# A change to a kernel

A Trainium2 kernel in raw Bass. Each change is traced through the code before it is run; then its result is given, and at the end why.

## The inputs

From the reference program:

~~~python
kernel_name = 'mk_decoder_preln_d2_seqx_r8_9543f6'
~~~

The reference program's inputs, by name, type and shape:

~~~text
x: float32 [8, 128, 256]
ctx_2048: float32 [8, 128, 256]
itok_BxS_0_1023: int32 [8, 128]
L0_attn_w_query: float32 [256, 2048]
L0_attn_wkv_a: float32 [256, 128]
L0_attn_wkv_b: float32 [64, 3072]
L0_attn_kv_norm_w: float32 [64]
L0_attn_out_proj_w: float32 [2048, 256]
L0_xattn_W_kvc: float32 [256, 64]
L0_xattn_W_dq: float32 [256, 96]
L0_xattn_W_uq: float32 [96, 2048]
L0_xattn_W_qr: float32 [96, 1024]
L0_xattn_W_uk: float32 [64, 2048]
L0_xattn_W_kr: float32 [64, 64]
L0_xattn_W_uv: float32 [64, 2048]
L0_xattn_W_o: float32 [2048, 256]
L0_ffn_gate_w: float32 [32, 256]
L0_ffn_gate_b: float32 [32]
L0_ffn_w_gate: float32 [32, 256, 128]
L0_ffn_b_gate: float32 [32, 128]
L0_ffn_w_up: float32 [32, 256, 128]
L0_ffn_b_up: float32 [32, 128]
L0_ffn_w_down: float32 [32, 128, 256]
L0_ffn_b_down: float32 [32, 256]
L1_attn_norm_w: float32 [256]
L1_attn_in_proj_w: float32 [1024, 256]
L1_attn_conv_w: float32 [512, 1, 4]
L1_attn_conv_b: float32 [512]
L1_attn_x_proj_w: float32 [33, 512]
L1_attn_dt_w: float32 [512, 1]
L1_attn_dt_b: float32 [512]
L1_attn_A_log: float32 [512, 16]
L1_attn_D_param: float32 [512]
L1_attn_out_proj_w: float32 [256, 512]
L1_xattn_w: float32 [256]
L1_xattn_u: float32 [256]
L1_ffn_w1: float32 [1024, 256]
L1_ffn_w2: float32 [256, 1024]
~~~

## The kernel

This version passes the check below. Parts that the changes do not touch are left out, as marked.

~~~python
import concourse.bass as bass
from concourse import mybir
from contextlib import ExitStack
fp32 = mybir.dt.float32
bf16 = mybir.dt.bfloat16
i32 = mybir.dt.int32
u32 = mybir.dt.uint32
ALU = mybir.AluOpType
ACT = mybir.ActivationFunctionType
AX = mybir.AxisListType
P = 128
NB = 8
D = 256
DC = D // P
# ... lines 15 to 23 left out
I = 128
# ... lines 25 to 38 left out
        self.eng, self.sem, self.base, self.n = eng, sem, 0, 0
# ... lines 40 to 48 left out
        self.before, self.per = self.n, per
# ... lines 50 to 53 left out
def decoder(nc, a, out):
    ctx = ExitStack()
    with ctx:
# ... lines 57 to 60 left out
        ps = ctx.enter_context(nc.psum_tensor("ps", [P, 8, 512], fp32))
# ... lines 62 to 76 left out
        ident = view(at, P); at += P
# ... lines 78 to 87 left out
        stats = view(at, NB * 6, "p (b k) -> p b k", b=NB); at += NB * 6
# ... lines 89 to 91 left out
        rstd, both = scales[:, 0], scales[:, 1]
# ... lines 93 to 137 left out
        class Norm:
            def __init__(self, tag, parts=((0, NB),), banks=(0, 1)):
                self.parts, self.banks = parts, banks
                self.stats_in = sem(tag + "_stats_in")
# ... lines 142 to 146 left out
            def dve_stats(self, eng, b):
                eng.bn_stats(stats[:, b, :], x[:, b, :]).then_inc(self.stats_in, 1)
            def dve_variance(self, eng, k=0):
                eng.wait_ge(self.stats_in, self.parts[k][1])
                for b in range(*self.parts[k]):
                    eng.bn_aggr(mv[:, b, :], stats[:, b, :]).then_inc(self.var_ready, 1)
            def dve_begin(self, eng, k):
                for b in range(*self.parts[k]):
                    self.dve_stats(eng, b)
# ... lines 156 to 162 left out
            def dve(self, eng, begun=False):
                if not begun:
                    for b in range(NB):
                        self.dve_stats(eng, b)
# ... lines 167 to 169 left out
            def pool_half(self, eng, k):
                first, end = self.parts[k]
                some = slice(first, end)
                eng.wait_ge(self.var_ready, end)
                eng.tensor_scalar(var_eps[:, some], mv[:, some, 1], LN_EPS, None, ALU.add).then_inc(self.rstd_ready, 1)
                eng.wait_ge(self.rstd_ready, 2 * k + 1)
                eng.tensor_tensor(rstd[:, some], var_eps[:, some], neg_half.to_broadcast([P, end - first]),
# ... lines 177 to 180 left out
            def pool_inverse_rms(self, eng, k, step, ms, dst):
# ... lines 182 to 187 left out
                eng.tensor_scalar(ms[:, some], ms[:, some], 1e-24 / D, None, ALU.max).then_inc(step, 1)
# ... lines 189 to 191 left out
            def pe(self, eng, tiles=(0, NB)):
                for b in range(*tiles):
# ... lines 194 to 196 left out
                    for c in range(DC):
                        at = (b % 2) * D + c * P
                        t = eng.transpose(ps[:, self.banks[(b // 2) % 2], at:at + P], h[:, b, c * P:(c + 1) * P], ident)
                    if b % 2:
                        t.then_inc(self.hT_done, 1)
            def act(self, eng, scale=None, pairs=(0, NB // 2), into=None):
                for k in range(*pairs):
                    eng.wait_ge(self.hT_done, k + 1)
                    src = ps[:, self.banks[k % 2], :].rearrange("p (b c t) -> p c b t", b=2, c=DC)
                    dst = hT[:, :, k * D:(k + 1) * D].rearrange("p c (b t) -> p c b t", b=2)
                    if into:
                        for c in range(DC):
                            t = eng.activation(into[c][:, 2 * k:2 * k + 2, 1:], src[:, c], ACT.Copy)
                        t.then_inc(self.hT_ready, 1)
                    elif scale is None:
                        eng.activation(dst, src, ACT.Copy).then_inc(self.hT_ready, 1)
                    else:
                        for c in range(DC):
                            t = eng.activation(dst[:, c], src[:, c], ACT.Copy, scale=scale[:, c:c + 1])
# ... lines 216 to 240 left out
        def pe_key_tokens(eng, L, K, bank, latents):
            eng.wait_ge(K.latent, latents)
            eng.wait_ge(K.rotated, 2)
            for b in range(NB):
                t = eng.transpose(ps[:, bank, b * R:(b + 1) * R], L["key"][0:R, 0, b * P:(b + 1) * P], ident[0:R, 0:R])
# ... lines 246 to 265 left out
        def act_key_latent(eng, L, K, half):
            eng.wait_ge(K.raw, half + 1)
            raw = ps[0:R, K.banks[half], :]
            eng.activation(L["key"][0:R, 0, half_of[half]], raw, ACT.Copy).then_inc(K.latent, 1)
            eng.activation(L["key"][R:P, 1, half_of[half]], raw, ACT.Copy).then_inc(K.latent, 1)
# ... lines 271 to 277 left out
        def act_key_place(eng, L, K, half, latent=False):
            ts = half_of[half]
            eng.wait_ge(K.rotated, half + 1)
            eng.activation(L["key"][0:R, 1, ts], L["key"][R:P, 0, ts], ACT.Copy).then_inc(K.placed, 1)
            if latent:
                eng.wait_ge(K.latent, half + 1)
                eng.activation(L["key"][R:P, 1, ts], L["key"][0:R, 0, ts], ACT.Copy).then_inc(K.placed, 1)
        def act_key_tokens(eng, L, K, bank):
            eng.wait_ge(K.tok_done, 1)
            eng.activation(L["kvn"], ps[:, bank, :].rearrange("p (b r) -> p b r", b=NB), ACT.Copy).then_inc(K.tok, 1)
# ... lines 288 to 307 left out
        def pe_vo(eng, name, m, bank):
            for pair in range(2):
                for e in range(2):
                    head = 4 * m + 2 * pair + e
                    t = eng.matmul(ps[e * R:(e + 1) * R, bank, pair * D:(pair + 1) * D],
# ... lines 313 to 316 left out
        with nc.Block() as block:
# ... lines 318 to 347 left out
            def _(eng):
                eng.memset(ident, 0.0).then_inc(s_const, 1)
# ... lines 350 to 353 left out
                eng.affine_select(out=ident, in_=ident, compare_op=ALU.not_equal, fill=1.0, base=0,
# ... lines 355 to 364 left out
                eng.tensor_copy(ident_b, ident).then_inc(s_const, 1)
# ... lines 366 to 404 left out
            def _(eng):
                for half in range(2):
                    act_key_latent(eng, LX, keysX, half)
                def absorbed(c):
                    eng.wait_ge(absA_done, c + 1)
                    dst = LA["wq"][:, c].rearrange("p (q e) m -> p q (e m)", e=2)
                    for e in range(2):
                        eng.activation(dst[:, :, 192 * e:192 * e + R], ps[:, 2 + e, :].rearrange("p (q r) -> p q r", r=R),
                                       ACT.Copy).then_inc(absA_ready, 1)
# ... lines 414 to 424 left out
                for g in range(2):
                    eng.wait_ge(absX_done, g + 1)
                    for e in range(2):
                        dst = LX["wq"][0:QC, 0, 8 * g:8 * g + 8].rearrange("p (q e) m -> p q (e m)", e=2)
                        src = ps[0:QC, ABSX_BANK[g], :].rearrange("p (q e r) -> p q e r", q=4, e=2)
                        t = eng.activation(dst[:, :, 192 * e:192 * e + R], src[:, :, e], ACT.Copy)
                    t.then_inc(absX_ready, 1)
                for n in (0, 2):
                    dst, src = vo_pair("A", n, VO_BANK[n])
                    eng.wait_ge(vo_done, n + 1)
                    eng.activation(dst, src, ACT.Copy).then_inc(vo_out["act"], 1)
# ... lines 436 to 523 left out
        hd = nc.dram_tensor("tokens", (T, D), fp32).ap()
        ys = nc.dram_tensor("expert_out", (RUNS * P, D), fp32).ap()
        wdn = view(A0, 8192, "p (e m) -> p e m", e=E)
        bias_gu = view(A0 + 10240, 2 * E, "p (e k) -> p e k", k=2)
        bias_dn = view(A0 + 10304, D)
# ... lines 529 to 534 left out
        stats_in, var_ready, eps_ready, rstd_ready = sem("stats_in"), sem("var_ready"), sem("eps_ready"), sem("rstd_ready")
# ... lines 536 to 540 left out
        with nc.Block() as block:
# ... lines 542 to 558 left out
            def _(eng):
# ... lines 560 to 581 left out
                def turn_probs(i):
# ... lines 583 to 585 left out
                    for j in range(GH):
                        t = eng.transpose(ps[:, 4, j * P:(j + 1) * P], pr[:, i % 3, j, :], ident)
# ... lines 588 to 597 left out
                def output(i):
# ... lines 599 to 602 left out
                    for j in range(GH // 2):
                        t = eng.matmul(ps[:, BANK_O[name], 0:D], uT[:, i % 2, j, :],
# ... lines 605 to 607 left out
                def turn_norm(name, b, i):
# ... lines 609 to 613 left out
                    for c in range(DC):
                        t = eng.transpose(ps[:, 4, c * P:(c + 1) * P], h[:, b, c * P:(c + 1) * P], ident)
# ... lines 616 to 664 left out
            def _(eng):
# ... lines 666 to 695 left out
                def residual(name, b):
                    n = end_no[name, b]
                    eng.wait_ge(o_done, last_of[name, b] + 1)
                    eng.tensor_tensor(x[:, b], x[:, b], ps[:, BANK_O[name], 0:D], ALU.add).then_inc(res_ready, 1)
                    eng.wait_ge(res_ready, n + 1)
                    eng.bn_stats(stats[:, b, :], x[:, b, :]).then_inc(stats_in, 1)
                    eng.wait_ge(stats_in, n + 1)
                    eng.bn_aggr(mv[:, b, :], stats[:, b, :]).then_inc(var_ready, 1)
# ... lines 704 to 748 left out
            def _(eng):
# ... lines 750 to 759 left out
                def probs(i):
# ... lines 761 to 763 left out
                    eng.activation(prT[:, i % 2].rearrange("p a e t -> p (a e t)"), ps[:, 4, :],
                                   ACT.Copy).then_inc(prT_ready, 1)
                def mixed(i):
# ... lines 767 to 769 left out
                    eng.activation(uT[:, i % 2], ps[:, 5, 0:2 * P].rearrange("p (a s) -> p a s", a=2),
                                   ACT.Copy).then_inc(uT_ready, 1)
                for t in range(SPAN + 1):
# ... lines 773 to 776 left out
                    if t < 4:
                        dst, src = vo_pair("X", t, BANK_O["X"])
                        eng.wait_ge(voX_done, t + 1)
                        eng.activation(dst, src, ACT.Copy).then_inc(voX_out, 1)
                    if t in turn_at:
                        name, b = turn_at[t]
                        eng.wait_ge(hT_done, end_no[name, b] + 1)
                        eng.activation(hT[:, :, b * P:(b + 1) * P], ps[:, 4, 0:D].rearrange("p (c t) -> p c t", c=DC),
                                       ACT.Copy).then_inc(hT_ready, 1)
                    if t in after_at:
                        name, b = after_at[t]
                        if name == "A":
                            eng.wait_ge(small_done, end_no[name, b] + 1)
                            eng.activation(LX["qc"][0:QC, b * P:(b + 1) * P], ps[0:QC, 4, 0:P], ACT.Copy).then_inc(small_ready, 1)
# ... lines 791 to 856 left out
        with nc.Block() as block:
# ... lines 858 to 909 left out
            def _(eng):
# ... lines 911 to 913 left out
                for k in range(2):
                    ns = slice(HM * k, HM * (k + 1))
                    eng.wait_ge(blk_ready, k + 1)
                    eng.activation(id_blk[:, 0, ns], at_blk[:, ns], ACT.Copy, scale=iotaT).then_inc(id_ready, 1)
                    for b in range(NB // 2 * k, NB // 2 * (k + 1)):
                        ns = slice(b * TOPK, (b + 1) * TOPK)
                        eng.activation(id_blk[:, 1, ns], at_blk[:, ns], ACT.Copy, scale=float(b)).then_inc(id_ready, 1)
            @block.tensor
            def _(eng):
# ... lines 923 to 931 left out
                eng.matmul(ps[0:1, 7, 0:NBLK], owner, ident[:, 0:NBLK], start=True, stop=True).then_inc(map_done, 1)
# ... lines 933 to 959 left out
        with nc.Block() as block:
# ... lines 961 to 985 left out
            def _(eng):
                def turn(s):
# ... lines 988 to 991 left out
                    for c in range(DC):
                        t = eng.transpose(ps[:, d, c * P:(c + 1) * P], xin[:, u, c * P:(c + 1) * P], ident)
# ... lines 994 to 1007 left out
                def down(s):
# ... lines 1009 to 1013 left out
                    eng.matmul(ps[:, 6 + d, 0:D], act_[:, d], wdn[:, bass.ds(e, 1), :].rearrange("p a m -> p (a m)"),
# ... lines 1015 to 1021 left out
                for g in range(2):
                    t = eng.transpose(ps[:, 4, g * P:(g + 1) * P],
                                      spread[:, 4 * g:4 * g + 4].rearrange("p b e -> p (b e)"), ident)
# ... lines 1025 to 1037 left out
            def _(eng):
                def tokens(s):
# ... lines 1040 to 1043 left out
                    eng.activation(xinT[:, d], ps[:, d, 0:D].rearrange("p (c t) -> p c t", c=DC),
                                   ACT.Copy).then_inc(xT_ready, 1)
# ... lines 1046 to 1051 left out
                def rows(s):
# ... lines 1053 to 1056 left out
                    eng.activation(yout[:, u], ps[:, 6 + s % 2, 0:D], ACT.Copy).then_inc(y_ready, 1)
                e_a = eng.alloc_register("e_a")
                def up_weights(s):
# ... lines 1060 to 1063 left out
                    eng.activation(wcur[:, s % 2, :, I:2 * I],
                                   wgu[:, :, bass.ds(e, 1), I:2 * I].rearrange("p c a m -> p c (a m)"),
                                   ACT.Copy).then_inc(wu_ready, 1)
# ... lines 1067 to 1073 left out
                eng.activation(weightT, ps[:, 4, 0:2 * P].rearrange("p (g t) -> p g t", g=2), ACT.Copy).then_inc(wT_ready, 1)
# ... lines 1075 to 1141 left out
        HALVES = ((0, NB // 2), (NB // 2, NB))
# ... lines 1143 to 1237 left out
        def out_project(eng, b, tiles):
            for c in tiles:
                t = eng.matmul(ps[:, OUT_BANK[b], 0:D], yg[:, c, b * P:(b + 1) * P], w_out[:, c, :],
                               start=c == 0, stop=c == CT - 1)
            return t
        with nc.Block() as block:
# ... lines 1244 to 1256 left out
            def _(eng):
# ... lines 1258 to 1277 left out
                for b in range(NB):
                    rows = slice((b % 4) * E, (b % 4 + 1) * E)
                    t = eng.matmul(ps[:, b, 0:D], weightT[rows, b // 4], bias_dn[rows],
# ... lines 1281 to 1310 left out
                for b in range(NB):
                    t = eng.transpose(ps[:, 7, b * E:(b + 1) * E], bcf[2 * E:3 * E, b * P:(b + 1) * P],
                                      ident[2 * E:3 * E, 2 * E:3 * E])
                t.then_inc(btok_done, 1)
                def turn_dtu(c):
# ... lines 1316 to 1322 left out
                    for b in range(NB):
                        at = (b % 4) * P
                        t = eng.transpose(ps[:, r + b // 4, at:at + P], dtu[:, c, b * P:(b + 1) * P], ident)
                    t.then_inc(dtuT_done, 1)
                def dBu_in(s):
# ... lines 1328 to 1337 left out
                    for b in range(NB):
                        at = (b % 4) * P
                        t = eng.transpose(psD[d][:, b // 4, at:at + P], sT[:, j % 2, b, k * P:(k + 1) * P], ident)
# ... lines 1341 to 1349 left out
                def y_sum(s):
# ... lines 1351 to 1357 left out
                    for r in range(2):
                        t = eng.matmul(ps[:, 2 * k + r, :], ident, half(hC[s % 4], r), start=False, stop=n == ST - 1)
# ... lines 1360 to 1384 left out
            def _(eng):
                eng.wait_ge(id3_ready, 1)
                eng.activation(sel[0:3 * E], id3[0:3 * E].unsqueeze(2).to_broadcast([3 * E, E, P]), ACT.Copy).then_inc(sel_ready, 1)
# ... lines 1388 to 1393 left out
                for j in range(KCONV):
                    eng.activation(diagW[:, j], ident, ACT.Copy, scale=cw[:, w0 + j:w0 + j + 1]).then_inc(diag_in, 1)
                for c in range(CT):
                    eng.activation(diagD[:, c], ident, ACT.Copy, scale=Dp[:, c:c + 1]).then_inc(diag_in, 1)
                def xi(n, k):
# ... lines 1399 to 1404 left out
                    eng.activation(padded[m][:, k * HB:(k + 1) * HB, PAD:], ps[:, XI_BANK[k][m], :].rearrange(tq, b=HB),
                                   ACT.Copy).then_inc(xi_ready, 1)
# ... lines 1407 to 1415 left out
                def bc_rows(k):
                    eng.wait_ge(proj_done, k + 1)
                    eng.activation(half(bcf[0:3 * E + 1], k), ps[0:3 * E + 1, PROJ_BANK[k], :],
                                   ACT.Copy).then_inc(bcf_ready, 1)
# ... lines 1420 to 1462 left out
                def turned_dtu(c):
                    r = 2 * (c % 2)
                    eng.wait_ge(dtuT_done, c + 1)
                    eng.activation(dtuT[:, :, c, :], ps[:, r:r + 2, :].rearrange("p k (b m) -> p (k b) m", b=4),
                                   ACT.Copy).then_inc(dtuT_ready, 1)
# ... lines 1468 to 1478 left out
                def scaled(i, first, end):
# ... lines 1480 to 1489 left out
                    for b in range(first, end):
                        eng.activation(sT[:, j % 2, b, :], dtuT[:, b, 2 * cp:2 * cp + 2, :].rearrange("p c m -> p (c m)"),
                                       ACT.Copy, scale=B_tok[:, b, n:n + 1]).then_inc(sT_ready, 1)
# ... lines 1493 to 1505 left out
            def _(eng):
                ch, cs = Chain(eng, s_comb), Chain(eng, s_scale)
                cv = Chain(eng, s_conv)
                def combine(b):
# ... lines 1510 to 1518 left out
                    normS.dve_stats(eng, b)
# ... lines 1520 to 1541 left out
                eng.tensor_reduce(id3[0:3 * E], ident[0:3 * E, 0:3 * E].rearrange("p (m n) -> p n m", m=3), AX.X,
# ... lines 1543 to 1547 left out
                for k in range(NB // 2):
                    eng.wait_ge(bias_done, k + 1)
                    two = x[:, 2 * k:2 * k + 2]
                    ch.mark(eng.tensor_tensor(two, two, ps[:, 2 * k:2 * k + 2, 0:D], ALU.add))
                ch.wait()
                eng.wait_ge(wsum_done, 1)
                eng.tensor_scalar(wcl, ps[:, 3, 300:302], 1.0 / (D * INNER), 1e-5, ALU.mult, ALU.max).then_inc(wcl_ready, 1)
# ... lines 1555 to 1612 left out
                        dt_and_dtu(3)
                    if s == 2 * ST - 1:
                        eng.wait_ge(dtu_ready, CT)
                    if s in (2 * ST + 1, 2 * ST + 2):
                        gate(s - 2 * ST - 1)
                eng.wait_ge(h_ready, SLOTS)
                eng.wait_ge(c_in[3], 16 * (2 * ST // 4))
                eng.wait_ge(y_done, SLOTS - 4)
                eng.tensor_tensor(hC[3], hst[3], Csb[3], ALU.mult).then_inc(hC_last, 1)
                eng.wait_ge(hC_last, 1)
                gate(2)
                gate(3)
            @block.gpsimd
            def _(eng):
                for b in range(NB):
                    if b >= 4:
                        eng.wait_ge(combined, b - 3)
                    for k in range(TOPK):
                        n = b * TOPK + k
                        eng.indirect_dma_start(ring[:, b % 4, k], None, ys,
                                               bass.IndirectOffsetOnAxis(ap=slot_i[:, n:n + 1].bitcast(u32), axis=0)
                                               ).then_inc(gathered[b % 4][k], 16)
                for u in range(4):
                    eng.memset(dA[u].rearrange(t8, b=NB)[:, :, 0:1], 0.0).then_inc(dA_zero, 1)
                some = slice(*HALVES[1])
                eng.wait_ge(roots_in, 2)
                eng.tensor_tensor(scales[:, :, some], roots[:, :, some],
                                  neg_half.unsqueeze(1).to_broadcast([P, 2, NB // 2]), ALU.pow).then_inc(roots_ready, 1)
                sp = Chain(eng, s_split)
                def split(k):
                    full, lo, hi, mid = (half(v, k) for v in (bcf, bct, bc3, bc3))
                    eng.wait_ge(bcf_ready, k + 1)
                    sp.link(eng.tensor_copy(hi[0:3 * E], full[0:3 * E]))
                    sp.link(eng.tensor_tensor(full[0:2 * E], full[0:2 * E], hi[0:2 * E], ALU.subtract))
                    sp.mark(eng.tensor_copy(mid[E:2 * E], full[E:2 * E]))
                    sp.link(eng.tensor_copy(lo[0:E], full[0:E]))
                    sp.link(eng.tensor_tensor(full[0:E], full[0:E], lo[0:E], ALU.subtract))
                    eng.tensor_copy(hi[0:E], full[0:E]).then_inc(bc3_ready, 1)
                eng.wait_ge(normS.h_ready, NB)
                eng.tensor_tensor(mean_rstd, mv[:, :, 0], rstd, ALU.mult).then_inc(res_step, 1)
                eng.wait_ge(res_step, 1)
                eng.tensor_scalar(rstd, rstd, 1.0, None, ALU.add).then_inc(res_step, 1)
                eng.wait_ge(res_step, 2)
                for b in range(NB):
                    eng.tensor_scalar(x[:, b, :], x[:, b, :], rstd[:, b:b + 1], mean_rstd[:, b:b + 1], ALU.mult,
                                      ALU.subtract)
                split(0)
                split(1)
                for s in range(SLOTS - 1):
                    i = state(s)
                    eng.wait_ge(h_ready, s + 1)
                    eng.wait_ge(c_in[i % 4], 16 * (i // 4 + 1))
                    if s >= 4:
                        eng.wait_ge(y_done, s - 3)
                    eng.tensor_tensor(hC[s % 4], hst[s % 4], Csb[i % 4], ALU.mult).then_inc(hC_ready, 1)
        o = W0
        vT = view(o, 2048, "p (c t) -> p c t", c=DC); o += 2048
        wkv_u = view(o, 2); o += 2
        wkv_w = view(o, 2); o += 2
        names = ("wp", "op", "sv", "sn", "zv", "zn", "ev", "tmp", "qp", "pp", "den", "num")
        W = {}
        for k, n in enumerate(names):
            W[n] = []
            for c in range(DC):
                if o + T + 8 > W0 + 16384 and o < W0 + 20480:
                    o = W0 + 20480
                W[n].append(view(o, T + 8)); o += T + 8
        assert o <= 51104, o
        op_done, op_ready = sem("out_proj_done"), sem("out_proj_added")
        normW = Norm("nW", parts=HALVES)
        normF = Norm("nF", parts=HALVES)
        kT_done, edges, o_ready = sem("wkv_kT"), sem("wkv_edges"), sem("wkv_max")
        s_ready, z_ready2 = sem("wkv_s"), sem("wkv_z")
        relu_step = sem("wkv_relu")
        a2_ready, e2_ready, a1_ready, e1_ready = sem("wkv_a2"), sem("wkv_e2"), sem("wkv_a1"), sem("wkv_e1")
        ev_ready, tmp_ready, s_w = sem("wkv_ev"), sem("wkv_e1v"), sem("wkv_step")
        den_ready, num_ready, ln_ready, inv_ready = sem("den_ready"), sem("num_ready"), sem("ln_ready"), sem("inv_ready")
        yw_ready, yT_done, xw_ready = sem("wkv_y"), sem("wkv_T_done"), sem("wkv_added")
        BIG = 1.0e38
        tb = "p (b t) -> p b t"
# ... lines 1693 to 1698 stand in the diff
        g1 = view(o, 2048, "p (d f) -> p d f", d=2); o += 2048
        g2 = view(o, 2048, "p (d f) -> p d f", d=2); o += 2048
        gq = view(o, 1024, "p (d f) -> p d f", dt=bf16, d=2); o += 1024
        gqT = view(o, 1024, "p (d k t) -> p d k t", dt=bf16, d=2, k=IC); o += 1024
        tv = view(o, 64, "p (n b) -> p n b", b=NB); o += 64
        hn = view(o, 2048, "p (b f) -> p b f", b=NB); o += 2048
        ss1, am1, r1, sc1, f1 = (tv[:, k] for k in range(5))
        tv2 = view(o, 64, "p (n b) -> p n b", b=NB); o += 64
        ss2, am2, r2, sc2, f2 = (tv2[:, k] for k in range(5))
        s_f = sem("ffn_step")
        r1_ready, hq_ready = sem("r1_ready"), sem("hq_ready")
        hqT_done, hqT_ready, up_done = sem("hqT_done"), sem("hqT_ready"), sem("up_done")
        g1_ready, g2_ready, ss2_ready, r2_ready, gq_ready = (sem("g1_ready"), sem("g2_ready"), sem("ss2_ready"),
                                                             sem("r2_ready"), sem("gq_ready"))
        gqT_done, gqT_ready, down_done, x_ready, stored = (sem("gqT_done"), sem("gqT_ready"), sem("down_done"),
                                                           sem("x_ready"), sem("out_stored"))
        TURNS = (((0, 2), psb[:, 0, 0:512]), ((2, 6), psb[:, 1, 0:1024]), ((6, 8), psb[:, 0, 512:1024]))
        LAST_BANK = (6, 0)
        def quant_scales(eng, ch, am, r, sc, f, w_clip):
            ch.link(eng.tensor_tensor(f, am, r, ALU.mult))
            ch.link(eng.tensor_scalar(f, f, 1e-5, 1.0 / 127.0, ALU.max, ALU.mult))
            ch.link(eng.reciprocal(sc, f))
            ch.link(eng.tensor_scalar(f, f, w_clip, None, ALU.mult))
        def quantise(eng, ch, dst, src, tmp, r, sc):
            ch.link(eng.tensor_scalar(tmp, src, r, sc, ALU.mult, ALU.mult))
            ch.link(eng.tensor_scalar(tmp, tmp, MAGIC, MAGIC + 127.0, ALU.add, ALU.min))
            return eng.tensor_scalar(dst, tmp, -MAGIC, -128.0, ALU.add, ALU.max)
        with nc.Block() as block:
            @block.sync
            def _(eng):
                load(eng, "uw", wkv_u, a["W_u"])
                load(eng, "uw", wkv_w, a["W_w"])
                load(eng, "vT", vT, a["ctxT"])
                for b in range(NB):
                    eng.wait_ge(x_ready, b + 1)
                    eng.dma_start(out[:, b], x[:, b]).then_inc(stored, 16)
                eng.wait_ge(stored, 16 * NB)
            @block.tensor
            def _(eng):
                for b in range(NB):
                    out_project(eng, b, range(2 if b < 4 else 0, CT)).then_inc(op_done, 1)
                for b in range(NB):
                    eng.wait_ge(normW.h_ready, b + 1)
                    for c in range(DC):
                        at = (b % 4) * P
# ... lines 1744 to 1756 stand in the diff
                    if k == 2:
                        eng.wait_ge(hqT_ready, 1)
                    for b in range(first, end):
                        for c in range(DC):
                            at = (b - first) * D + c * P
                            t = eng.transpose(bank[:, at:at + P], hq[:, b, c * P:(c + 1) * P], ident_b)
                    t.then_inc(hqT_done, 1)
                def up_(b):
                    d = b % 2
                    eng.wait_ge(hqT_ready, 1 + (b >= 2) + (b >= 6))
                    if b >= 2:
                        eng.wait_ge(g1_ready, b - 1)
                    for half in range(2):
                        for k in range(DC):
                            t = eng.matmul(ps[:, 2 + 2 * d + half, :], hqT[:, b, k], w1q[:, k, half * 512:(half + 1) * 512],
                                           start=k == 0, stop=k == DC - 1)
                    t.then_inc(up_done, 1)
                def down(b):
                    d = b % 2
                    eng.wait_ge(gq_ready, b + 1)
                    if b:
                        eng.wait_ge(gqT_ready, b)
                    for k in range(IC):
                        t = eng.transpose(psb[:, 6, k * P:(k + 1) * P], gq[:, d, k * P:(k + 1) * P], ident_b)
                    t.then_inc(gqT_done, 1)
                    eng.wait_ge(gqT_ready, b + 1)
                    if b:
                        eng.wait_ge(x_ready, b)
# ... lines 1785 to 1790 stand in the diff
                turn(2)
                for b in range(NB):
                    if b + 1 < NB:
                        up_(b + 1)
                    if b:
                        down(b - 1)
                eng.wait_ge(gqT_ready, NB - 1)
                for n in range(2):
                    eng.wait_ge(gq_ready, NB + n)
                    for k in range(4 * n, 4 * n + 4):
                        t = eng.transpose(psb[:, LAST_BANK[n], (k - 4 * n) * P:(k - 4 * n + 1) * P],
                                          gq[:, (NB - 1) % 2, k * P:(k + 1) * P], ident_b)
                    t.then_inc(gqT_done, 1)
                eng.wait_ge(x_ready, NB - 1)
                for n in range(2):
                    eng.wait_ge(gqT_ready, NB + n)
                    for k in range(4 * n, 4 * n + 4):
                        t = eng.matmul(ps[:, 7, 0:D], gqT[:, (NB - 1) % 2, k], w2q[:, k, :], start=k == 0, stop=k == IC - 1)
                t.then_inc(down_done, 1)
            @block.gpsimd
            def _(eng):
                loaded(eng, "uw")
                for c in range(DC):
                    eng.tensor_copy(W["wp"][c][:, 0:T], wkv_w[:, c:c + 1].to_broadcast([P, T])).then_inc(edges, 1)
                for c in range(DC):
                    for n, v in (("sv", -BIG), ("zv", BIG)):
                        eng.memset(W[n][c][:, 0:T].rearrange(tb, b=NB)[:, :, 0:1], v).then_inc(edges, 1)
                    for n in ("qp", "pp"):
                        eng.memset(W[n][c][:, 0:1], 0.0).then_inc(edges, 1)
                eng.wait_ge(edges, DC)
                for c in range(DC):
                    eng.memset(W["wp"][c][:, 0:T].rearrange(tb, b=NB)[:, :, 0:1], -BIG).then_inc(edges, 1)
                normW.pool(eng)
                loaded(eng, "vT")
                for c in range(DC):
                    eng.wait_ge(e2_ready, c + 1)
                    eng.tensor_tensor(W["ev"][c][:, 0:T], W["sv"][c][:, 0:T], vT[:, c], ALU.mult).then_inc(ev_ready, 1)
                    eng.wait_ge(e1_ready, c + 1)
                    eng.tensor_tensor(W["tmp"][c][:, 0:T], W["zn"][c][:, 0:T], vT[:, c], ALU.mult).then_inc(tmp_ready, 1)
                for k in range(len(HALVES)):
                    normF.pool_half(eng, k)
                    normF.pool_inverse_rms(eng, k, r1_ready, ss1, r1)
                for b in range(NB):
                    eng.wait_ge(ss2_ready, b + 1)
                    eng.tensor_scalar(ss2[:, b:b + 1], ss2[:, b:b + 1], 1e-24, 1.0 / INNER, ALU.max, ALU.mult).then_inc(r2_ready, 1)
                    eng.wait_ge(r2_ready, 2 * b + 1)
                    eng.tensor_tensor(r2[:, b:b + 1], ss2[:, b:b + 1], neg_half, ALU.pow).then_inc(r2_ready, 1)
            @block.scalar
            def _(eng):
                for c in range(DC):
                    w = {n: W[n][c][:, 0:T] for n in names}
                    r = 4 * c
                    eng.wait_ge(s_ready, c + 1)
                    eng.wait_ge(edges, 5 * DC)
                    eng.activation(w["sn"], w["sv"], ACT.Relu, scale=-1.0).then_inc(relu_step, 1)
                    eng.wait_ge(relu_step, r + 1)
                    eng.activation(w["sv"], w["sv"], ACT.Relu).then_inc(relu_step, 1)
                    eng.activation(two_banks(A2_BANK[c]), w["sn"], ACT.Exp, scale=-1.0).then_inc(a2_ready, 1)
                    eng.wait_ge(relu_step, r + 2)
                    eng.activation(w["sv"], w["sv"], ACT.Exp, scale=-1.0).then_inc(e2_ready, 1)
                    eng.wait_ge(z_ready2, c + 1)
                    eng.activation(w["zn"], w["zv"], ACT.Relu, scale=-1.0).then_inc(relu_step, 1)
                    eng.wait_ge(relu_step, r + 3)
                    eng.activation(w["zv"], w["zv"], ACT.Relu).then_inc(relu_step, 1)
                    eng.activation(w["zn"], w["zn"], ACT.Exp, scale=-1.0).then_inc(e1_ready, 1)
                    eng.wait_ge(relu_step, r + 4)
                    if c:
                        eng.wait_ge(z_ready2, DC)
                    eng.activation(two_banks(A1_BANK[c]), w["zv"], ACT.Exp, scale=-1.0).then_inc(a1_ready, 1)
                for c in range(DC):
                    w = {n: W[n][c][:, 0:T] for n in names}
                    eng.wait_ge(den_ready, c + 1)
# ... lines 1863 to 1868 stand in the diff
                    eng.activation(hqT[:, first:end], bank.rearrange("p (b k t) -> p b k t", k=DC, t=P),
                                   ACT.Copy).then_inc(hqT_ready, 1)
                def inner_turned(b):
                    eng.wait_ge(gqT_done, b + 1)
                    if b >= 2:
                        eng.wait_ge(down_done, b - 1)
                    eng.activation(gqT[:, b % 2], psb[:, 6, :].rearrange("p (k t) -> p k t", k=IC),
                                   ACT.Copy).then_inc(gqT_ready, 1)
                turned(0)
                for b in range(NB):
                    d = b % 2
                    eng.wait_ge(up_done, b + 1)
                    eng.activation(g1[:, d], ps[:, 2 + 2 * d:4 + 2 * d, :].rearrange("p k m -> p (k m)"), ACT.Gelu,
                                   scale=f1[:, b:b + 1]).then_inc(g1_ready, 1)
                    eng.wait_ge(g1_ready, b + 1)
                    if b >= 2:
                        eng.wait_ge(gq_ready, b - 1)
                    eng.activation(g2[:, d], g1[:, d], ACT.Gelu).then_inc(g2_ready, 1)
                    eng.wait_ge(g2_ready, b + 1)
                    eng.activation(g1[:, d], g2[:, d], ACT.Square, accum_out=ss2[:, b:b + 1]).then_inc(ss2_ready, 1)
                    if b < 2:
                        turned(b + 1)
                    if b:
                        inner_turned(b - 1)
                for n in range(2):
                    eng.wait_ge(gqT_done, NB + n)
                    eng.activation(gqT[:, (NB - 1) % 2, 4 * n:4 * n + 4],
                                   psb[:, LAST_BANK[n], 0:512].rearrange("p (k t) -> p k t", k=4),
                                   ACT.Copy).then_inc(gqT_ready, 1)
            @block.vector
            def _(eng):
                ch = Chain(eng, s_w)
                for b in range(NB + 1):
                    if b < NB:
                        eng.wait_ge(op_done, b + 1)
                        eng.tensor_tensor(x[:, b], x[:, b], ps[:, OUT_BANK[b], 0:D], ALU.add).then_inc(op_ready, 1)
                    if b:
                        eng.wait_ge(op_ready, b)
                        normW.dve_stats(eng, b - 1)
                    if b == NB // 2:
                        normW.dve_variance(eng, 0)
                normW.dve_variance(eng, 1)
                normW.dve(eng, True)
                eng.wait_ge(kT_done, NB)
                eng.wait_ge(edges, 6 * DC)
                for c in range(DC):
                    w = {n: W[n][c][:, 0:T] for n in names}
                    b3 = {n: w[n].rearrange(tb, b=NB) for n in ("sv", "zv", "op")}
                    k = two_banks(K_BANK[c])
                    k3 = k.rearrange(tb, b=NB)
                    u_, w_ = wkv_u[:, c:c + 1], wkv_w[:, c:c + 1]
                    eng.tensor_tensor_scan(w["op"], w["wp"], k, -BIG, ALU.add, ALU.max).then_inc(o_ready, 1)
                    eng.wait_ge(o_ready, c + 1)
                    eng.scalar_tensor_tensor(b3["sv"][:, :, 1:], b3["op"][:, :, 0:P - 1], w_, k3[:, :, 1:], ALU.add,
                                             ALU.subtract).then_inc(s_ready, 1)
                    eng.scalar_tensor_tensor(b3["zv"][:, :, 1:], k3[:, :, 1:], u_, b3["op"][:, :, 0:P - 1], ALU.add,
                                             ALU.subtract).then_inc(z_ready2, 1)
                for c in range(DC):
                    w = {n: W[n][c][:, 0:T] for n in names}
                    a2, a1 = two_banks(A2_BANK[c]), two_banks(A1_BANK[c])
                    eng.wait_ge(a2_ready, c + 1)
                    eng.wait_ge(e2_ready, c + 1)
                    ch.mark(eng.tensor_tensor_scan(W["qp"][c][:, 1:T + 1], a2, w["sv"], 0.0, ALU.mult, ALU.add))
                    eng.wait_ge(ev_ready, c + 1)
                    ch.link(eng.tensor_tensor_scan(W["pp"][c][:, 1:T + 1], a2, w["ev"], 0.0, ALU.mult, ALU.add))
                    eng.wait_ge(a1_ready, c + 1)
                    eng.wait_ge(e1_ready, c + 1)
                    ch.link(eng.tensor_tensor(a2, a1, w["qp"], ALU.mult))
                    eng.tensor_tensor(w["den"], a2, w["zn"], ALU.add).then_inc(den_ready, 1)
                    ch.link(eng.tensor_tensor(a1, a1, w["pp"], ALU.mult))
                    eng.wait_ge(tmp_ready, c + 1)
                    eng.tensor_tensor(w["num"], a1, w["tmp"], ALU.add).then_inc(num_ready, 1)
                for c in range(DC):
                    w = {n: W[n][c][:, 0:T] for n in names}
                    r0, t0 = w["sn"], w["zv"]
                    eng.wait_ge(inv_ready, c + 1)
                    ch.link(eng.tensor_tensor(t0, w["den"], r0, ALU.mult))
# ... lines 1946 to 1959 stand in the diff
                def hidden(first, end):
                    for b in range(first, end):
                        cf.mark(eng.tensor_scalar(hn[:, b], h[:, b], r1[:, b:b + 1], sc1[:, b:b + 1], ALU.mult, ALU.mult))
                    cf.wait()
                    some = slice(first, end)
                    cf.link(eng.tensor_scalar(hn[:, some], hn[:, some], MAGIC, MAGIC + 127.0, ALU.add, ALU.min))
                    eng.tensor_scalar(hq[:, some], hn[:, some], -MAGIC, -128.0, ALU.add,
# ... lines 1967 to 1972 stand in the diff
                    eng.wait_ge(r1_ready, 4 * k + 4)
                    quant_scales(eng, cf, am1[:, some], r1[:, some], sc1[:, some], f1[:, some], wcl[:, 0:1])
                    if k == 0:
                        hidden(0, 2)
                hidden(2, NB)
                for b in range(NB):
                    d = b % 2
                    one = slice(b, b + 1)
                    eng.wait_ge(g2_ready, b + 1)
                    cf.link(eng.tensor_reduce(am2[:, one], g2[:, d], AX.X, ALU.max, apply_absolute_value=True))
                    eng.wait_ge(r2_ready, 2 * b + 2)
                    quant_scales(eng, cf, am2[:, one], r2[:, one], sc2[:, one], f2[:, one], wcl[:, 1:2])
                    if b >= 2:
                        eng.wait_ge(gqT_done, b - 1)
                    if b < NB - 1:
                        quantise(eng, cf, gq[:, d], g2[:, d], g2[:, d], r2[:, one], sc2[:, one]).then_inc(gq_ready, 1)
                    else:
                        for piece in (slice(0, 512), slice(512, 1024)):
                            quantise(eng, cf, gq[:, d, piece], g2[:, d, piece], g2[:, d, piece], r2[:, one],
                                     sc2[:, one]).then_inc(gq_ready, 1)
                    if b:
                        eng.wait_ge(down_done, b)
                        eng.scalar_tensor_tensor(x[:, b - 1], ps[:, 7, 0:D], f2[:, b - 1:b], x[:, b - 1], ALU.mult,
                                                 ALU.add).then_inc(x_ready, 1)
                eng.wait_ge(down_done, NB)
                eng.scalar_tensor_tensor(x[:, NB - 1], ps[:, 7, 0:D], f2[:, NB - 1:NB], x[:, NB - 1], ALU.mult,
                                         ALU.add).then_inc(x_ready, 1)
def kernel(**inputs):
    import numpy as np
    import concourse.bacc as _bacc
    from concourse import mybir as _mybir
    from concourse.bass_utils import run_bass_kernel_spmd as _run
    g = {k: np.asarray(v) for k, v in inputs.items()}
    arrays = {}
    def put(name, v):
        arrays[name] = np.ascontiguousarray(v)
    def chunked(w, parts=P):
        return w.reshape(-1, parts, w.shape[-1]).transpose(1, 0, 2)
    pos = np.arange(P, dtype=np.float32)
    fA = (1.0 / np.float32(10000.0) ** (np.arange(0, R, 2, dtype=np.float32) / np.float32(R))).astype(np.float32)
    fX = (1.0 / np.float32(10000.0) ** (np.arange(R // 2, dtype=np.float32) / np.float32(R // 2))).astype(np.float32)
    idx = np.arange(R) // 2
    paired = np.arange(R).reshape(2, R // 2).T.ravel()
    sign = np.where(np.arange(R) % 2 == 0, -1.0, 1.0)
    for name, f in (("A", fA), ("X", fX)):
        ang = (pos[None, :] * f[idx][:, None]).astype(np.float32).astype(np.float64)
        c, s = np.cos(ang).astype(np.float32), (np.sin(ang) * sign[:, None]).astype(np.float32)
        one = np.ones_like(c)
        put("cos" + name, np.stack([np.concatenate([one, c]), np.concatenate([c, one])], 1))
        put("sin" + name, np.concatenate([s, s]))
    put("x", g["x"].transpose(1, 0, 2))
    put("ctxT", chunked(g["ctx_2048"].reshape(T, D).T))
    put("seg", g["itok_BxS_0_1023"].T)
    wq = g["L0_attn_w_query"].reshape(D, H, 2, R)
    put("A_qnT", wq[:, :, 0].reshape(D, H // 2, 2, R).transpose(2, 3, 1, 0).reshape(P, H // 2, D))
    pe = wq[:, :, 1].reshape(DC, P, H, R).transpose(1, 0, 2, 3)
    put("A_qr", pe.reshape(P, DC, H // 2, 2 * R))
    wkvb = g["L0_attn_wkv_b"].reshape(R, H, R + VH)
    put("A_kbT", wkvb[:, :, :R].reshape(R, H // 2, 2, R).transpose(2, 3, 1, 0).reshape(P, H // 2, R))
    put("A_vT", wkvb[:, :, R:].transpose(2, 1, 0))
    put("A_o", g["L0_attn_out_proj_w"].reshape(H, VH, D).transpose(1, 0, 2))
    kva = chunked(g["L0_attn_wkv_a"])
    put("A_wkv", kva)
    put("A_norm", np.concatenate([g["L0_attn_kv_norm_w"]] * 2).reshape(P, 1))
    put("X_kvcT", g["L0_xattn_W_kvc"].T)
    put("X_kr", g["L0_xattn_W_kr"][:, paired])
    put("X_kvc", chunked(g["L0_xattn_W_kvc"]))
    put("X_uqT", g["L0_xattn_W_uq"].reshape(QC, H, VH).transpose(2, 1, 0))
    put("X_ukT", g["L0_xattn_W_uk"].reshape(R, H, VH).transpose(2, 1, 0))
    put("X_vT", g["L0_xattn_W_uv"].reshape(R, H, VH).transpose(2, 1, 0))
    put("X_o", g["L0_xattn_W_o"].reshape(H, VH, D).transpose(1, 0, 2))
    qr = g["L0_xattn_W_qr"].reshape(QC, H, R)[..., paired]
    put("X_qr", qr.reshape(QC, H // 2, 2 * R))
    put("X_dq", chunked(g["L0_xattn_W_dq"]))
    gu = np.concatenate([g["L0_ffn_w_gate"], g["L0_ffn_w_up"]], -1)
    put("E_gu", gu.reshape(E, DC, P, 2 * I).transpose(2, 1, 0, 3))
    put("E_dn", g["L0_ffn_w_down"].transpose(1, 0, 2))
    put("E_gate", chunked(g["L0_ffn_gate_w"].T))
    put("E_gate_b", np.tile(g["L0_ffn_gate_b"].reshape(1, E), (P, 1)))
    put("E_bias", np.stack([g["L0_ffn_b_gate"].T, g["L0_ffn_b_up"].T], -1))
# ... lines 2053 to 2069 left out
    out = nc.dram_tensor("out_x", (P, NB, D), fp32, kind="ExternalOutput").ap()
# ... lines 2071 to 2073 left out
~~~

## The check

Each version is built for the chip and then run in the instruction-level simulator with its race detector on. The run must end, and the outputs must be finite and agree with the reference within bounds. A version can fail by a data race, a semaphore race, a deadlock, NaN or inf, wrong values, a read of memory that it has not written, or a refusal by the build. The simulator fills memory that was never written with NaN and refuses most reads of bytes that still belong to an earlier tile.

## Change 1, to the kernel above

~~~diff
--- before.py
+++ after.py
@@ -1693,6 +1693,7 @@
         def two_banks(r):
             return ps[:, r:r + 2, :].rearrange("p k m -> p (k m)")
         K_BANK, A2_BANK, A1_BANK = (0, 2), (4, 0), (6, 2)
+        Y_BANK = (4, 5, 6, 7, 0, 1, 2, 3)
         o = W0
         hq = view(o, 1024, "p (b f) -> p b f", dt=bf16, b=NB); o += 1024
         hqT = view(o, 1024, "p (b k t) -> p b k t", dt=bf16, b=NB, k=DC); o += 1024
@@ -1744,13 +1745,16 @@
                         t = eng.transpose(ps[:, K_BANK[c] + b // 4, at:at + P], h[:, b, c * P:(c + 1) * P], ident)
                     t.then_inc(kT_done, 1)
                 for b in range(NB):
-                    if b == 0:
-                        eng.wait_ge(yw_ready, DC)
-                    if b >= 4:
-                        eng.wait_ge(xw_ready, b - 3)
-                    for c in range(DC):
-                        t = eng.transpose(ps[:, 4 + b % 4, c * P:(c + 1) * P], W["num"][c][:, b * P:(b + 1) * P], ident)
-                    t.then_inc(yT_done, 1)
+                    if b % 4 == 0:
+                        eng.wait_ge(num_ready, b // 4 + 1)
+                    eng.matmul(ps[:, Y_BANK[b], 0:D], ident, x[:, b], start=True, stop=False)
+                for c in range(DC):
+                    eng.wait_ge(yw_ready, c + 1)
+                    for b in range(NB):
+                        t = eng.matmul(ps[:, Y_BANK[b], c * P:(c + 1) * P], W["num"][c][:, b * P:(b + 1) * P], ident,
+                                       start=False, stop=c == DC - 1)
+                        if c == DC - 1:
+                            t.then_inc(yT_done, 1)
                 def turn(k):
                     (first, end), bank = TURNS[k]
                     eng.wait_ge(hq_ready, end)
@@ -1785,6 +1789,7 @@
                     for k in range(IC):
                         t = eng.matmul(ps[:, 7, 0:D], gqT[:, d, k], w2q[:, k, :], start=k == 0, stop=k == IC - 1)
                     t.then_inc(down_done, 1)
+                eng.wait_ge(xw_ready, NB)
                 turn(0)
                 up_(0)
                 turn(1)
@@ -1863,6 +1868,9 @@
                     eng.activation(w["sn"], w["den"], ACT.Ln).then_inc(ln_ready, 1)
                     eng.wait_ge(ln_ready, c + 1)
                     eng.activation(w["sn"], w["sn"], ACT.Exp, scale=-1.0).then_inc(inv_ready, 1)
+                for b in range(NB):
+                    eng.wait_ge(normF.stats_in, b + 1)
+                    eng.activation(x[:, b], ps[:, Y_BANK[b], 0:D], ACT.Copy).then_inc(xw_ready, 1)
                 def turned(k):
                     (first, end), bank = TURNS[k]
                     eng.wait_ge(hqT_done, k + 1)
@@ -1946,14 +1954,10 @@
                     ch.link(eng.scalar_tensor_tensor(t0, t0, -2.0, r0, ALU.add, ALU.mult))
                     eng.wait_ge(num_ready, c + 1)
                     eng.scalar_tensor_tensor(w["num"], t0, -1.0, w["num"], ALU.mult, ALU.mult).then_inc(yw_ready, 1)
-                for b in range(NB + 1):
-                    if b < NB:
-                        eng.wait_ge(yT_done, b + 1)
-                        eng.tensor_tensor(x[:, b], x[:, b], ps[:, 4 + b % 4, 0:D], ALU.add).then_inc(xw_ready, 1)
-                    if b:
-                        eng.wait_ge(xw_ready, b)
-                        normF.dve_stats(eng, b - 1)
-                    if b == NB // 2:
+                for b in range(NB):
+                    eng.wait_ge(yT_done, b + 1)
+                    eng.bn_stats(stats[:, b, :], ps[:, Y_BANK[b], 0:D]).then_inc(normF.stats_in, 1)
+                    if b == NB // 2 - 1:
                         normF.dve_variance(eng, 0)
                 normF.dve_variance(eng, 1)
                 cf = Chain(eng, s_f)
@@ -1967,6 +1971,7 @@
                                       ALU.max).then_inc(hq_ready, end - first)
                 for k, (first, end) in enumerate(HALVES):
                     some = slice(first, end)
+                    eng.wait_ge(xw_ready, end)
                     normF.dve_end(eng, k)
                     eng.wait_ge(normF.h_ready, end)
                     cf.link(eng.tensor_reduce(am1[:, some], h[:, some], AX.X, ALU.max, apply_absolute_value=True))
~~~

### Trace

1. Hunks in order.
   - `Y_BANK = (4, 5, 6, 7, 0, 1, 2, 3)` is a new name.
   - The PE's eight transpose pairs become one identity matmul of `x[:, b]` per bank, then accumulating matmuls of `W["num"][c]`. Semaphores are `num_ready`, `yw_ready`, `yT_done`. The `xw_ready` wait for bank reuse goes.
   - `eng.wait_ge(xw_ready, NB)` stands before `turn(0)`.
   - ACT gains eight copies PSUM to `x`, waiting `normF.stats_in` and incrementing `xw_ready`.
   - DVE loses the residual add. `bn_stats` reads PSUM directly.
   - DVE waits `xw_ready` up to `end` before `normF.dve_end`.

2. Arithmetic of the first matmul. `eng.matmul(ps[:, Y_BANK[b], 0:D], ident, x[:, b], ...)` computes ident.T @ x, that is x with tokens on partitions, 256 fp32 columns, half of one 2 KiB bank. Both operands are fp32 in SBUF. The second has lhsT = `num[c]` columns b*128 to b*128+127, [channel, token], and rhs `ident`, so the result is [token, channel] at columns c*128. That is the transpose formerly produced by `eng.transpose`, and it lands where the old add put it.

3. Do the accumulate flags add up? For b=0, bank 4, `start=True` clears the bank's bits and sets columns 0 to 255. At c=0, `start=False` adds into columns 0 to 127; at c=1 into 128 to 255. The Trainium skill's PSUM page says a matmul without `first_mm` adds where the bit is set. Eight groups are open together, but in eight different banks, so no `start=True` clears another's bits. Each bank receives one `start=True`. The sum is x + y in each.

4. Columns 0 to 127 never receive a matmul with `stop=True`; only columns 128 to 255 do at c=1. Does that spoil the read? The same page gives the last flag no observable effect on the chip, and the c=1 matmul with `stop=True` is the last one of that bank in any case. It closes the bank's group before `yT_done` counts.

5. Are banks 4 to 7 free at b=0? `wait_ge(num_ready, 1)`. The last users of 4 to 7 before this are `A2_BANK[0]=4` and `A1_BANK[0]=6`. ACT wrote them at c=0, and DVE waited `a2_ready` and `a1_ready` at 1. The DVE readers are the `qp` and `pp` scans, a2=a1*qp, `den`, a1=a1*pp, `num`. The last is `eng.tensor_tensor(w["num"], a1, w["tmp"], ALU.add).then_inc(num_ready, 1)`.

6. `den` reads a2 (banks 4, 5) and carries `den_ready`, not `num_ready`. Could it still be reading when the PE writes bank 4? VectorE is a strict FIFO, and between `den` and `num` stands `ch.link` of a1*pp. From its uses elsewhere link appears to mark and wait on completion; its body is left out. Two later DVE instructions have then drained behind `den` before the increment. In a strict FIFO the increment on the later `num` covers `den` too. `den` is finished.

7. Banks 0 to 3 at b=4: `wait_ge(num_ready, 2)`. These held `K_BANK` (0,1 and 2,3), then `A2_BANK[1]=0`, `A1_BANK[1]=2`. The K values were last read by the scans and s/z ops before `z_ready2` 2. At b=0 to 3, ACT may be writing banks 0 to 3 for c=1 while the PE writes 4 to 7: disjoint banks. By `num_ready` 2 the c=1 reads are over. No collision.

8. Is `x[:, b]` final when the PE reads it? DVE wrote it under `op_ready`; `normW` produced `h` from it, and the PE waited `normW.h_ready` up to 8 for the K transposes before this point. Nothing writes `x` again until ACT's copy.

9. Does `num` hold the finished value? It is rewritten in place with `yw_ready`. The PE waits `yw_ready` c+1 at each c: 1, then 2. The identity matmuls of `x[:, b]` before these waits do not read `num`. At c=1, b=0 to 7 increments `yT_done` to 1 through 8, always after `yw_ready` 2.

10. DVE consumer. b=0 waits `yT_done` 1 and reads bank 4 while the PE writes bank 5. A middle trip, b=3: waits 4, reads bank 7, PE at bank 0 or later. Last, b=7: waits 8, bank 3. PSUM is a legal VectorE read, with a single tensor input. `stats_in` reaches 4 at b=3, matching `wait_ge(self.stats_in, self.parts[0][1])` = 4; `dve_variance(eng, 1)` waits 8.

11. ACT copy. `wait_ge(normF.stats_in, b + 1)` orders it after the DVE read of that bank, hence after `yT_done` b+1. ACT on bank 4 with DVE on bank 5 and PE on bank 6 is legal. Writing `x[:, b]` against the PE's read of it: that matmul precedes the `yT_done` increments in PE program order, where matmuls complete in order. ScalarE's output here is SBUF fp32.

12. Does anyone read `x` too early? `normF.dve_end(eng, k)` now follows `wait_ge(xw_ready, end)`, with 4 and 8. The body of `dve_end` is left out, but it is on DVE behind that wait. The final `scalar_tensor_tensor` on `x[:, b - 1]` comes after `xw_ready` 8. The output DMA waits `x_ready`.

13. Can the waits close a cycle? DVE needs `yT_done` from the PE; the PE needs only `num_ready` and `yw_ready` for it, both already issued by DVE. ACT needs `stats_in` 8, which DVE gives without waiting on ACT in that loop. DVE then needs `xw_ready` 4 and 8; ACT reaches both before `turned(0)`. The PE waits 8, then `hq_ready` 2. GpSimd needs `var_ready` 4, given at b=3. Everything advances.

14. The removed `xw_ready` b-3 wait guarded the reuse of four banks; now eight banks serve eight tiles. After them `turn(0)` writes bank 0 and `up_(0)` banks 2 and 3. `hq_ready` 2 could arrive with only `xw_ready` 4, while ACT still reads banks 0 to 3. The added `eng.wait_ge(xw_ready, NB)` closes that.

15. FFN buffers alias the W area: `tv` at W0+8192..8256 overlays `sv` c=1 (7212..8244) and `sn` c=0 (from 8244). GpSimd may write `ss1`, `r1` from `var_ready` 4. That implies `yT_done` 4, so `yw_ready` 2, when `sv` and `sn` are spent. `num` starts above W0+20480, past `tv2`'s end at W0+10368, so the PE's remaining c=1 reads are untouched. `hq` and `hqT` are written only after all eight stats.

16. Semaphores: `xw_ready` now has a single incrementer, ACT; `normF.stats_in` only DVE; `yT_done` only the PE. No wait can be met by a foreign increment.

17. Weighing: the riskiest new access is the PE overwriting bank 4 early, closed by `num_ready` 1, together with the later reuse of banks 0 to 3, closed by `xw_ready` NB. What remains is small doubt over the open stop flag on columns 0 to 127 and over unprinted helpers. The forecast is a pass.

Verdict before the run: it passes the check (chance of passing: 87 in 100).

### Result

The version passed the check.

## Why change 1 passed

A near version failed with a data race:

~~~text
PsumBankConflict: PSUM bank conflict (core 0): PE WRITE(ps) and the earlier Activation READ(ps) both use PSUM bank 0, partitions 0-31, and nothing orders them: the earlier instruction is Activation instruction #1069 and engine PE is only synchronized with Activation instructions through #1068.
Prior Instruction I-14040 : ACT Activation wait:S[nF_stats_in]>=5 out=[dt.float32@arena_set+1024:[[53200, 128], [1, 256]]] in=[dt.float32@ps_set:[[4096, 128], [1, 256]], 0, 1, 0] func=ActivationFunctionType.Copy  update:S[wkv_added]++1
[cut]
~~~

From that version to this one:

~~~diff
--- before.py
+++ after.py
@@ -1790,4 +1790,5 @@
                         t = eng.matmul(ps[:, 7, 0:D], gqT[:, d, k], w2q[:, k, :], start=k == 0, stop=k == IC - 1)
                     t.then_inc(down_done, 1)
+                eng.wait_ge(xw_ready, NB)
                 turn(0)
                 up_(0)
~~~

The weak place is the handover of PSUM bank 0 from the residual sum to the FFN. `Y_BANK = (4, 5, 6, 7, 0, 1, 2, 3)` puts tile 4 in bank 0. ACT copies it out with `eng.activation(x[:, b], ps[:, Y_BANK[b], 0:D], ACT.Copy).then_inc(xw_ready, 1)`. The first FFN transposes, `turn(0)`, write `psb[:, 0, 0:512]`, the same bank.

`turn(0)` itself waits only for `hq_ready` 2. DVE gives that in `hidden(0, 2)`, after `eng.wait_ge(xw_ready, end)` with `end` 4. That covers the copies of tiles 0 to 3, not tile 4.

The near version lacks `eng.wait_ge(xw_ready, NB)` before `turn(0)`. Its message names an ACT read with `nF_stats_in` >= 5 and output offset 1024 = 4 * 256, which is tile 4. PE was synchronized only through #1068, likely the tile 3 copy. The PE write is not identified beyond bank 0; likely it is `turn(0)`.

The other early writers were already ordered: `up_(0)` waits `hqT_ready` 1, which ACT raises after all eight copies, and `turn(1)` needs `hq_ready` 6, which follows `xw_ready` 8 on DVE.

The deciding rule comes from the message and the Trainium skill's PSUM page: two engines on one bank and quadrant must be ordered by a semaphore. Whether the passing version runs clean on a chip is not run.

The trace in hindsight. The forecast was right. Step 14 decided it: `hq_ready` 2 needs only `xw_ready` 4, and the PE wait for `NB` covers the rest. Recounted: `up_(0)` had its own order through `hqT_ready`, so only bank 0 at `turn(0)` was exposed; the step did not separate these. The W area sums of step 15 hold, with `num` from W0+29768 to W0+31832. 

Step 6 rested on the left-out body of `link`, and step 12 on that of `dve_end`. The simulator's pass settles the unclosed stop flag on columns 0 to 127 for the check; for the chip it rests on the skill page's measurement.

To carry over. When a change moves PSUM evacuation to another engine and spreads it over more banks, trace the next writer of each bank back to a wait that covers that bank's own last read. A wait reached through a third engine may cover only the first half of the tiles.
